# A change to a kernel

A Trainium2 kernel in raw Bass. Each change is traced through the code before it is run; then its result is given, and at the end why.

## The inputs

From the reference program:

~~~python
kernel_name = 'mk_recurrent_d1_jaxref_r4_9e49bf'
~~~

The reference program's inputs, by name, type and shape:

~~~text
L0_attn_hidden_states: float32 [4, 512, 512]
L0_attn_slope_rate: float32 [16, 1, 1]
L0_attn_w_qkv: float32 [6144, 512]
L0_attn_w_gate: float32 [2048, 512]
L0_attn_w_out: float32 [512, 2048]
L0_attn_norm_w: float32 [2048]
L0_ffn_router_weight: float32 [64, 512]
L0_ffn_router_bias: float32 [64]
L0_ffn_expert_bias: float32 [64, 512]
~~~

## The kernel

This version passes the check below. Parts that the changes do not touch are left out, as marked.

~~~python
from contextlib import ExitStack
import concourse.bass as bass
from concourse import mybir
from concourse.alu_op_type import AluOpType as ALU
F32 = mybir.dt.float32
F32R = mybir.dt.float32r
ACT = mybir.ActivationFunctionType
AX = mybir.AxisListType
P = 128
NBATCH, SEQ, HID = 4, 512, 512
NHEAD, HD = 16, 128
CH = 128
NCH = SEQ // CH
KC = HID // P
PAIRS = NHEAD // 2
NEXP, TOPK = 64, 8
VR = 2 * HD + NEXP
LN_EPS, RMS_EPS = 1e-5, 1e-6
FILLS = 8
LAST_FILLS = 10
LAST = PAIRS - 1
POOL_TILES = (0, 2)
def lightning_block(nc: bass.Bass, x, wqk, wv, wg, wo, slope, norm_w, router_w, router_b, expert_b,
# ... lines 24 to 26 left out
    with ExitStack() as ctx:
        def sb(name, shape, dt=F32):
            return ctx.enter_context(nc.sbuf_tensor(name, shape, dt))
        def sem(name):
            return ctx.enter_context(nc.semaphore(name))
        xt_hi = sb("xt_hi", [P, KC, NBATCH * SEQ], F32R)
        xt_lo = sb("xt_lo", [P, KC, NBATCH * SEQ], F32R)
        acc = sb("acc", [P, NBATCH, NCH, HID])
# ... lines 35 to 66 left out
        NEG_SLOPE, KEY_DECAY, BLOCK_DECAY = range(3)
# ... lines 68 to 87 left out
        def bank(name):
            return ctx.enter_context(nc.psum_tensor(name, [P, 512], F32))
# ... lines 90 to 93 left out
        head_ps = bank("head_ps")
# ... lines 95 to 97 left out
        last_out_ps = (proj_ps[1], head_ps, score_ps, kv_ps)
        def xt_bank(b, k):
            return (out_ps + [score_ps, kv_ps])[k] if b == 0 else out_ps[k % 2]
# ... lines 101 to 123 left out
        proj_done, proj_taken = sem("proj_done"), sem("proj_taken")
# ... lines 125 to 129 left out
        head_done, gated_set = sem("head_done"), sem("gated_set")
        gate_h, gate_l = sem("gate_h"), sem("gate_l")
        square_set, square_used = sem("square_set"), sem("square_used")
# ... lines 133 to 139 left out
        FFN_STEPS = 10
        LN_STEPS = NCH + 5
        RMS_STEPS = 5
        def fills_before(step, last):
            return FILLS * step + (LAST_FILLS - FILLS) * (step - NBATCH * LAST if last else 0)
        def residual(n):
            return (k_t if n >= NBATCH * NCH - 2 else res_row)[:, n % 2, :]
        block = ctx.enter_context(nc.Block())
        @block.sync
        def _(sp):
            for c in range(NCH):
                sp.dma_start(acc[:, 0, c, :], x_t[0][:, c, :]).then_inc(x0_in[c], 16)
            sp.dma_start(land_a[:, :], wqk[0]).then_inc(wqk_in, 16)
            sp.dma_start(tab[:, :, :], tables).then_inc(const_in, 16)
            sp.dma_start(cols[:, :], columns).then_inc(const_in, 16)
            sp.dma_start(slopes[:, :], slope).then_inc(const_in, 16)
            sp.dma_start(norms[:, :], norm_w).then_inc(const_in, 16)
            sp.dma_start(land_v[:, :], wv[0]).then_inc(wv_in, 16)
            for b in range(1, NBATCH):
                sp.dma_start(acc[:, b, :, :], x_t[b]).then_inc(x_in[b], 16)
            sp.dma_start(router_row, router_w).then_inc(ffn_const_in, 16)
            sp.dma_start(router_bias[:, :], router_b).then_inc(ffn_const_in, 16)
            for half in range(2):
                sp.dma_start(expert_row[half * NEXP:(half + 1) * NEXP, :], expert_b).then_inc(ffn_const_in, 16)
            def load_gate_out(pair):
                sp.wait_ge(wqk_l, pair + 1)
                sp.dma_start(land_a[:, 0:1024], wg[pair]).then_inc(wg_in, 16)
                sp.dma_start(land_a[:, 1024:2048], wo[pair]).then_inc(wo_in, 16)
            load_gate_out(0)
            with sp.Fori(1, PAIRS) as pair:
                sp.wait_ge(wv_l, pair)
                sp.dma_start(land_v[:, :], wv[pair]).then_inc(wv_in, 16)
                sp.wait_ge(wg_l, pair)
                sp.wait_ge(wo_l, pair)
                sp.dma_start(land_a[:, :], wqk[pair]).then_inc(wqk_in, 16)
                load_gate_out(pair)
            def load_res(b, c):
                n = b * NCH + c
                if n >= NBATCH * NCH - 2:
                    sp.wait_ge(score_done, 2 * NBATCH * PAIRS)
                    dst = k_t[:, n % 2, :]
                else:
                    dst = res_row[:, n % 2, :]
                    if n >= 2:
                        sp.wait_ge(summed, n - 1)
                    else:
                        sp.wait_ge(wv_l, PAIRS)
                sp.dma_start(dst, x_t[b][:, c, :]).then_inc(res_in[n % 2], 16)
            sp.wait_ge(wg_l, PAIRS)
            sp.wait_ge(wo_l, PAIRS)
            sp.dma_start(ffn_row, x_t[0]).then_inc(ffn_in, 16)
            load_res(0, 0)
            load_res(0, 1)
            for b in range(NBATCH):
                for c in range(NCH):
                    n = b * NCH + c
                    if b == NBATCH - 1 and c in POOL_TILES:
                        sp.wait_ge(pool_summed, POOL_TILES.index(c) + 1)
                    else:
                        sp.wait_ge(summed, n + 1 - (sum(t < c for t in POOL_TILES) if b == NBATCH - 1 else 0))
                    sp.dma_start(out_t[b][:, c, :], acc[:, b, c, :]).then_inc(stored, 16)
                    if n + 2 < NBATCH * NCH - 2:
                        load_res((n + 2) // NCH, (n + 2) % NCH)
                if b + 1 < NBATCH:
                    sp.dma_start(ffn_row, x_t[b + 1]).then_inc(ffn_in, 16)
                if b == NBATCH - 2:
                    load_res(NBATCH - 1, 2)
                    load_res(NBATCH - 1, 3)
            sp.wait_ge(stored, 16 * NBATCH * NCH)
        @block.tensor
        def _(pe):
            def product(dst, w_hi, w_lo, m_hi, m_lo, first, last):
                pe.matmul(dst, w_hi, m_hi, start=first, stop=False)
                pe.matmul(dst, w_hi, m_lo, start=False, stop=False)
                return pe.matmul(dst, w_lo, m_hi, start=False, stop=last)
            def turn_rows(b, chunks):
                for k in chunks:
# ... lines 217 to 221 left out
                    for c in range(NCH):
                        if k == 0:
                            pe.wait_ge(ln_row, NCH * b + c + 1)
                        last = pe.transpose(xt_bank(b, k)[:, c * P:(c + 1) * P],
                                            acc[:, b, c, k * P:(k + 1) * P], ident)
                    last.then_inc(xt_turned, 1)
            def free_bank(base, fill, first):
                if not (first and fill < 2):
                    pe.wait_ge(proj_taken, base + fill - 1)
                return proj_ps[fill % 2]
            def project(base, b, fill, w_hi, w_lo, first, by_chunk=False):
                ps = free_bank(base, fill, first)
                for k in range(KC):
                    if by_chunk:
                        pe.wait_ge(xt_l, KC * b + k + 1)
                    cols_b = slice(b * SEQ, (b + 1) * SEQ)
                    last = product(ps[:, :], w_hi[:, k, :], w_lo[:, k, :], xt_hi[:, k, cols_b],
                                   xt_lo[:, k, cols_b], k == 0, k == KC - 1)
                last.then_inc(proj_done, 1)
            def project_v(base, b, half):
                ps = free_bank(base, 4 + half, False)
                for i in range(2):
                    tok = b * SEQ + (2 * half + i) * P
                    for k in range(KC):
                        last = product(ps[:, i * 256:(i + 1) * 256], xt_hi[:, k, tok:tok + P],
                                       xt_lo[:, k, tok:tok + P], wv_hi[:, k, 0:2 * HD],
                                       wv_lo[:, k, 0:2 * HD], k == 0, k == KC - 1)
                last.then_inc(proj_done, 1)
            def project_v_logits(base, b, tile):
                ps = free_bank(base, 4 + tile, False)
                tok = b * SEQ + tile * P
                for k in range(KC):
                    last = product(ps[:, 0:VR], xt_hi[:, k, tok:tok + P], xt_lo[:, k, tok:tok + P],
                                   wv_hi[:, k, :], wv_lo[:, k, :], k == 0, k == KC - 1)
                last.then_inc(proj_done, 1)
# ... lines 257 to 269 left out
            def kv_products(step, v_taken, h, first):
                pe.wait_ge(k_row_set, 2 * step + h + 1)
                pe.wait_ge(proj_taken, v_taken)
                if not (first and h == 0):
                    pe.wait_ge(state_set, (NCH - 1) * (2 * step + h))
                for c in range(NCH - 1):
                    last = pe.matmul(kv_ps[:, c * HD:(c + 1) * HD], k_row[:, h, c, :],
                                     v_row[:, c, h * HD:(h + 1) * HD], start=True, stop=True)
                last.then_inc(kv_done, 1)
            def head_output(step, h, first, ps=head_ps):
                pe.wait_ge(probs_set, 2 * step + h + 1)
                pe.wait_ge(q_decayed, 2 * step + h + 1)
                pe.wait_ge(state_set, (NCH - 1) * (2 * step + h + 1))
                if not (first and h == 0) and ps is head_ps:
                    pe.wait_ge(square_set, 2 * step + h)
                for c in range(NCH):
                    at = slice(c * CH, (c + 1) * CH)
                    last = pe.matmul(ps[:, at], v_row[:, c, h * HD:(h + 1) * HD], probs[:, h, c, :],
                                     start=True, stop=c == 0)
                    if c:
                        last = pe.matmul(ps[:, at], state[:, c - 1, :], q_t[:, h, at],
                                         start=False, stop=True)
                last.then_inc(head_done, 1)
            def output_projection(step, pair_after, first):
                pe.wait_ge(gate_l, 2 * step + 2)
                pe.wait_ge(wo_l, pair_after)
                for c in range(NCH):
                    if not (first and c < 2):
                        pe.wait_ge(acc_set, NCH * step + c - 1)
                    at = slice(c * P, (c + 1) * P)
                    for h in range(2):
                        last = product(out_ps[c % 2][:, :], gate_hi[:, h, at], gate_lo[:, h, at],
                                       wo_hi[:, h, :], wo_lo[:, h, :], h == 0, h == 1)
                    last.then_inc(out_done, 1)
            def last_projection(c, h):
                step = NBATCH * PAIRS - 1
                pe.wait_ge(gate_l, 2 * step + h + 1)
                if h == 0 and c == 0:
# ... lines 308 to 312 left out
                at = slice(c * P, (c + 1) * P)
                last = product(last_out_ps[c][:, :], gate_hi[:, h, at], gate_lo[:, h, at], wo_hi[:, h, :],
                               wo_lo[:, h, :], h == 0, h == 1)
                if h == 1:
                    last.then_inc(out_done, 1)
            def turn_top(b):
                pe.wait_ge(ffn_step, FFN_STEPS * (b + 1))
                for c in range(NCH):
                    last = pe.transpose(turn_ps[:, c * P:(c + 1) * P],
                                        top_parts[:, c, :, :].rearrange("p s e -> p (s e)").bitcast(F32), ident)
                last.then_inc(top_turned, 1)
            def bias_product(c, ps):
                pe.matmul(ps[:, :], top_t[:, c, :], expert_hi[:, :], start=True, stop=False)
                pe.matmul(ps[:, :], top_t[:, c, :], expert_lo[:, :], start=False, stop=True).then_inc(bias_done, 1)
            def bias_products(b, tiles):
                pe.wait_ge(top_set, b + 1)
                for c in tiles:
                    if c >= 2:
                        pe.wait_ge(ffn_sum, NCH * b + c - 1)
                    else:
                        pe.wait_ge(acc_set, NCH * (NBATCH * LAST + b))
                    bias_product(c, out_ps[c % 2])
            def sum_squares(b):
                pe.wait_ge(square_used, 2 * (NBATCH * LAST + b + 1))
                pe.wait_ge(top_set, b + 1)
                for c in range(NCH):
                    tok = b * SEQ + c * P
                    last = pe.matmul(turn_ps[:, c:c + 1], acc_sq[:, tok:tok + P], cols[:, 1:2],
                                     start=True, stop=True)
                last.then_inc(rms_done, 1)
            def step_of(pair, b, peel_first=False, peel_last=False):
                step = NBATCH * pair + b
                first = peel_first and b == 0
                base = fills_before(step, peel_last)
                gate = (LAST_FILLS if peel_last else FILLS) - 2
                if b == 0 and not first:
                    pe.wait_ge(wqk_l, pair + 1)
                if first:
                    pe.wait_ge(first_l, 1)
                project(base, b, 0, wqk_hi[:, 0], wqk_lo[:, 0], first, by_chunk=peel_first)
                if peel_last and b:
                    bias_products(b - 1, (0, 1))
                if not first:
                    head_output(step - 1, 1, False)
                if first:
                    pe.wait_ge(wqk_l, 1)
                project(base, b, 1, wqk_hi[:, 1], wqk_lo[:, 1], first)
                if peel_last and b:
                    bias_products(b - 1, (2, 3))
                project(base, b, 2, wqk_hi[:, 2], wqk_lo[:, 2], first)
                if peel_last and b:
                    sum_squares(b - 1)
                if not first:
                    if peel_last and b:
                        pe.wait_ge(ffn_sum, NCH * b)
                    output_projection(step - 1, pair if b == 0 else pair + 1, first=peel_first and b == 1)
                if peel_last and b:
                    pe.wait_ge(rms_root, b)
                turn_and_score(step, base, 0, first)
                project(base, b, 3, wqk_hi[:, 3], wqk_lo[:, 3], first)
                if b == 0:
                    pe.wait_ge(wv_l, pair + 1)
                if peel_last:
                    if b == 0:
                        pe.wait_ge(ffn_const_l, 2)
                    project_v_logits(base, b, 0)
                    project_v_logits(base, b, 1)
                    turn_and_score(step, base, 1, first)
                    project_v_logits(base, b, 2)
                    project_v_logits(base, b, 3)
                else:
                    project_v(base, b, 0)
                    turn_and_score(step, base, 1, first)
                    project_v(base, b, 1)
                if b == 0:
                    pe.wait_ge(wg_l, pair + 1)
                project(base, b, gate, wg_hi[:, 0], wg_lo[:, 0], first)
                turn_next = peel_first and b + 1 < NBATCH
                if turn_next:
                    turn_rows(b + 1, (0, 1))
                kv_products(step, base + gate, 0, first)
                project(base, b, gate + 1, wg_hi[:, 1], wg_lo[:, 1], first)
                if turn_next:
                    turn_rows(b + 1, (2, 3))
                kv_products(step, base + gate, 1, first)
                head_output(step, 0, first)
                if peel_last:
                    turn_top(b)
# ... lines 401 to 407 left out
            for b in range(NBATCH):
                step_of(LAST, b, peel_last=True)
            pe.wait_ge(proj_taken, fills_before(NBATCH * PAIRS, True) - 1)
            head_output(NBATCH * PAIRS - 1, 1, False, ps=last_head_ps)
            pe.wait_ge(top_set, NBATCH)
            for c in range(NCH):
                if c == 2:
                    pe.wait_ge(acc_set, NCH * (NBATCH * PAIRS - 1))
                bias_product(c, last_bias_ps[c])
            pe.wait_ge(wo_l, PAIRS)
            last_projection(0, 0)
            last_projection(1, 0)
# ... lines 420 to 426 left out
        def _(act):
            def decays(pair):
                act.wait_ge(cols_set, pair + 1)
                for h in range(2):
                    head = pair_cols[:, h, NEG_SLOPE:NEG_SLOPE + 1]
                    act.activation(decay[:, h, 0, :], lag, ACT.Exp, scale=head)
                    last = act.activation(decay[:, h, 1, :], query_pos, ACT.Exp, scale=head)
                last.then_inc(decay_exp, 1)
            def split_hi(src, hi, arrived, done, pair):
                act.wait_ge(arrived, 16 * (pair + 1))
                act.activation(hi, src, ACT.Copy).then_inc(done, 1)
            def first_part(lo, hi):
                act.wait_ge(wqk_in, 16)
                return act.activation(wqk_hi[:, lo:hi, :, :].rearrange("p a k o -> p (a k o)"),
                                      land_a[:, lo * KC * HD:hi * KC * HD], ACT.Copy)
            def wqk_part(pair):
                split_hi(land_a[:, :], wqk_hi[:, :, :, :].rearrange("p a k o -> p (a k o)"), wqk_in, wqk_h, pair)
            def wv_part(pair):
                split_hi(land_v[:, :].rearrange("p (k o) -> p k o", k=KC), wv_hi[:, :, 0:2 * HD], wv_in, wv_h, pair)
            def wg_part(pair):
                split_hi(land_a[:, 0:1024], wg_hi[:, :, :, :].rearrange("p a k o -> p (a k o)"), wg_in, wg_h, pair)
            def wo_part(pair):
                split_hi(land_a[:, 1024:2048], wo_hi[:, :, :].rearrange("p a f -> p (a f)"), wo_in, wo_h, pair)
            def root_std(b):
                act.wait_ge(ln_stat, LN_STEPS * b + NCH)
                act.activation(newton[:, 0, :], mean_var[:, NCH * b:NCH * (b + 1), 1], ACT.Sqrt,
                               bias=eps[:, 0:1]).then_inc(ln_std, 1)
            def xt_hi_part(b, chunks):
                for k in chunks:
                    n = KC * b + k
                    act.wait_ge(xt_turned, n + 1)
                    act.activation(xt_hi[:, k, b * SEQ:(b + 1) * SEQ], xt_bank(b, k)[:, :],
                                   ACT.Copy).then_inc(xt_h, 1)
            def take(base, fill, dst, func, scale=1.0):
                act.wait_ge(proj_done, base + fill + 1)
                act.activation(dst, proj_ps[fill % 2][:, :], func, scale=scale).then_inc(proj_taken, 1)
            def take_v_logits(base, b, tile):
                act.wait_ge(proj_done, base + 4 + tile + 1)
                ps = proj_ps[tile % 2]
                if b:
                    act.wait_ge(ffn_step, FFN_STEPS * b)
                act.activation(score[:, tile, :], ps[:, 2 * HD:VR], ACT.Copy).then_inc(logit_taken, 1)
                act.activation(v_row[:, tile, :], ps[:, 0:2 * HD], ACT.Silu).then_inc(proj_taken, 1)
            def take_k_rows(pair, step, h, first):
                act.wait_ge(turn_done, 2 * step + h + 1)
                if not first:
                    act.wait_ge(kv_done, 2 * step + h - 1)
                act.activation(k_row[:, h, :, :].rearrange("p c d -> p (c d)"), turn_ps[:, 0:(NCH - 1) * HD],
                               ACT.Copy, scale=pair_cols[:, h, KEY_DECAY:KEY_DECAY + 1]).then_inc(k_row_set, 1)
            def gated_hi(step, h, pair, first, ps=head_ps):
                act.wait_ge(gated_set, 2 * step + h + 1)
                if not (first and h == 0):
                    act.wait_ge(square_used, 2 * step + h)
                act.activation(square[:, :], ps[:, :], ACT.Square).then_inc(square_set, 1)
                if not first:
                    act.wait_ge(out_done, NCH * step)
                act.wait_ge(norm_set, pair + 1)
                act.activation(gate_hi[:, h, :], gated[:, h, :], ACT.Copy,
                               scale=pair_norm[:, h:h + 1]).then_inc(gate_h, 1)
            def exp_scores(b):
                act.wait_ge(ffn_step, FFN_STEPS * b + 3)
                act.activation(score[:, :, :], score[:, :, :], ACT.Exp).then_inc(score_exp, 1)
            def silu_ffn(b, tiles):
                for c in tiles:
                    act.wait_ge(ffn_sum, NCH * b + c + 1)
                    act.activation(ffn_row[:, c, :], ffn_row[:, c, :], ACT.Silu).then_inc(ffn_silu, 1)
            def root_rms(b):
                act.wait_ge(rms_done, b + 1)
                if b:
                    act.wait_ge(rms_step, RMS_STEPS * b)
                act.activation(rms[:, :], turn_ps[:, 0:NCH], ACT.Sqrt, bias=eps[:, 1:2],
                               scale=1.0 / (NHEAD * HD))
                act.activation(rms_base[:, :], turn_ps[:, 0:NCH], ACT.Identity, bias=eps[:, 1:2],
                               scale=1.0 / (NHEAD * HD)).then_inc(rms_root, 1)
            def step_of(pair, b, peel_first=False, peel_last=False):
                step = NBATCH * pair + b
                first = peel_first and b == 0
                last_first = peel_first and b == 1
                base = fills_before(step, peel_last)
                gate = (LAST_FILLS if peel_last else FILLS) - 2
                for h in range(2):
                    if not first:
                        act.wait_ge(head_done, 2 * step + h - 1)
                    if not (first and h == 1):
                        take(base, 2 * h, q_t[:, h, :], ACT.Silu)
                    if h == 0 and not first:
                        gated_hi(step - 1, 1, pair if b else pair - 1, last_first)
                    if first and h == 1:
                        wv_part(0)
                        act.wait_ge(ffn_const_in, 64)
                        act.activation(wv_hi[:, :, 2 * HD:VR], router_row, ACT.Copy).then_inc(ffn_const_h, 1)
                        act.activation(expert_hi[:, :], expert_row, ACT.Copy).then_inc(ffn_const_h, 1)
                        wg_part(0)
                        take(base, 2, q_t[:, 1, :], ACT.Silu)
                    if h == 1:
                        if peel_last and b:
                            silu_ffn(b - 1, (2, 3))
                            root_rms(b - 1)
                        if b == 0 and not first:
                            act.wait_ge(proj_done, FILLS * step)
                            wg_part(pair)
                        take_k_rows(pair, step, 0, first)
                    if not first:
                        act.wait_ge(score_done, 2 * step + h - 1)
                    take(base, 2 * h + 1, k_t[:, h, :], ACT.Silu)
                    if h == 0 and peel_last and b:
                        silu_ffn(b - 1, (0, 1))
                if first:
                    wo_part(0)
                if peel_first and b + 1 < NBATCH:
                    root_std(b + 1)
                if b == 0 and not first:
                    act.wait_ge(out_done, NCH * step)
                    wo_part(pair)
                if not first:
                    act.wait_ge(head_done, 2 * step)
                if peel_last:
                    take_v_logits(base, b, 0)
                    take_v_logits(base, b, 1)
                    take_k_rows(pair, step, 1, first)
                    take_v_logits(base, b, 2)
                    take_v_logits(base, b, 3)
                    exp_scores(b)
                else:
                    take(base, 4, v_row[:, 0:2, :].rearrange("p c d -> p (c d)"), ACT.Silu)
                    take_k_rows(pair, step, 1, first)
                    take(base, 5, v_row[:, 2:4, :].rearrange("p c d -> p (c d)"), ACT.Silu)
                if b == NBATCH - 1 and not peel_last:
                    act.wait_ge(proj_done, FILLS * step + 6)
                    wqk_part(pair + 1)
                    wv_part(pair + 1)
                if first:
                    act.wait_ge(ffn_const_l, 2)
                else:
                    act.wait_ge(gate_l, 2 * step - 1)
                take(base, gate, gated[:, 0, :], ACT.Tanh, 0.5)
                if peel_first and b + 1 < NBATCH:
                    xt_hi_part(b + 1, (0, 1))
                if not first:
                    act.wait_ge(gate_l, 2 * step)
                take(base, gate + 1, gated[:, 1, :], ACT.Tanh, 0.5)
                if peel_first and b + 1 < NBATCH:
                    xt_hi_part(b + 1, (2, 3))
                gated_hi(step, 0, pair, first)
                if b == NBATCH - 1 and not peel_last:
                    act.wait_ge(probs_set, 2 * step + 2)
                    act.wait_ge(q_decayed, 2 * step + 2)
                    decays(pair + 1)
            act.wait_ge(eps_set, 2)
            act.preload_act_table(ACT.Sqrt)
            root_std(0)
            first_part(0, 1).then_inc(first_h, 1)
            first_part(1, 4).then_inc(wqk_h, 1)
            xt_hi_part(0, range(KC))
            act.wait_ge(setup_v, 2)
            act.activation(key_decay, key_decay, ACT.Exp).then_inc(setup_a, 1)
            act.activation(block_decay, neg_slope, ACT.Exp, scale=float(CH)).then_inc(setup_a, 1)
            decays(0)
            for b in range(NBATCH):
                step_of(0, b, peel_first=True)
            with act.Fori(1, LAST) as pair:
                for b in range(NBATCH):
                    step_of(pair, b)
            for b in range(NBATCH):
                step_of(LAST, b, peel_last=True)
            gated_hi(NBATCH * PAIRS - 1, 1, LAST, False, ps=last_head_ps)
            silu_ffn(NBATCH - 1, range(NCH))
            root_rms(NBATCH - 1)
        @block.gpsimd
        def _(pool):
            pool.memset(eps[:, 0:1], LN_EPS).then_inc(eps_set, 1)
            pool.memset(eps[:, 1:2], RMS_EPS).then_inc(eps_set, 1)
            pool.memset(acc_sq[:, :], 0.0).then_inc(sq_zeroed, 1)
            pool.wait_ge(sq_zeroed, 1)
            def mask_decay(pair):
                pool.wait_ge(decay_exp, pair + 1)
                for h in range(2):
                    last = pool.tensor_tensor(decay[:, h, 0, :], decay[:, h, 0, :], mask, ALU.mult)
                last.then_inc(decay_set, 1)
            def step_of(pair, b, peel_first=False):
                step = NBATCH * pair + b
                if b == 0:
                    mask_decay(pair)
                cols_b = acc_sq[:, b * SEQ:(b + 1) * SEQ]
                for h in range(2):
                    pool.wait_ge(square_set, 2 * step + h + 1)
                    if not (peel_first and b == 0 and h == 0):
                        pool.wait_ge(square_used, 2 * step + h)
                    pool.tensor_tensor(cols_b, cols_b, square[:, :], ALU.add).then_inc(square_used, 1)
            pool.wait_ge(const_in, 64)
            for b in range(NBATCH):
                step_of(0, b, peel_first=True)
            with pool.Fori(1, PAIRS) as pair:
                for b in range(NBATCH):
                    step_of(pair, b)
            for i, c in enumerate(POOL_TILES):
                n = NCH * (NBATCH - 1) + c
                pool.wait_ge(scaled, n + 1)
                pool.wait_ge(res_in[n % 2], 16 * (n // 2 + 1))
                dst = acc[:, NBATCH - 1, c, :]
                pool.tensor_tensor(dst, dst, residual(n), ALU.add).then_inc(pool_summed, 1)
        @block.vector
        def _(dve):
            def split_lo(src, hi, lo, hi_done, done, pair):
                dve.wait_ge(hi_done, pair + 1)
                dve.tensor_tensor(lo, src, hi.bitcast(F32), ALU.subtract).then_inc(done, 1)
            def first_part(lo, hi):
                return dve.tensor_tensor(wqk_lo[:, lo:hi, :, :].rearrange("p a k o -> p (a k o)"),
                                         land_a[:, lo * KC * HD:hi * KC * HD],
                                         wqk_hi[:, lo:hi, :, :].rearrange("p a k o -> p (a k o)").bitcast(F32),
                                         ALU.subtract)
            def wqk_part(pair):
                split_lo(land_a[:, :], wqk_hi[:, :, :, :].rearrange("p a k o -> p (a k o)"),
                         wqk_lo[:, :, :, :].rearrange("p a k o -> p (a k o)"), wqk_h, wqk_l, pair)
            def wv_part(pair):
                split_lo(land_v[:, :].rearrange("p (k o) -> p k o", k=KC), wv_hi[:, :, 0:2 * HD],
                         wv_lo[:, :, 0:2 * HD], wv_h, wv_l, pair)
            def wg_part(pair):
                split_lo(land_a[:, 0:1024], wg_hi[:, :, :, :].rearrange("p a k o -> p (a k o)"),
                         wg_lo[:, :, :, :].rearrange("p a k o -> p (a k o)"), wg_h, wg_l, pair)
            def wo_part(pair):
                split_lo(land_a[:, 1024:2048], wo_hi[:, :, :].rearrange("p a f -> p (a f)"),
                         wo_lo[:, :, :].rearrange("p a f -> p (a f)"), wo_h, wo_l, pair)
            def refine(dst, root, base, spare, done, at):
                dve.reciprocal(dst, root).then_inc(done, 1)
                dve.wait_ge(done, at + 1)
                dve.tensor_tensor(spare, dst, dst, ALU.mult).then_inc(done, 1)
                dve.wait_ge(done, at + 2)
                dve.tensor_tensor(spare, spare, base, ALU.mult).then_inc(done, 1)
                dve.wait_ge(done, at + 3)
                dve.tensor_scalar(spare, spare, -0.5, 1.5, ALU.mult, ALU.add).then_inc(done, 1)
                dve.wait_ge(done, at + 4)
                dve.tensor_tensor(dst, dst, spare, ALU.mult).then_inc(done, 1)
                dve.wait_ge(done, at + 5)
            def normalise(b):
# ... lines 662 to 665 left out
                for c in range(NCH):
                    if b == 0:
                        dve.wait_ge(x0_in[c], 16)
                    dve.bn_stats(stats[:, c, :], acc[:, b, c, :]).then_inc(stats_in, 1)
                dve.wait_ge(stats_in, NCH * (b + 1))
                for c in range(NCH):
# ... lines 672 to 679 left out
                for c in range(NCH):
                    n = NCH * b + c
                    dve.tensor_scalar(acc[:, b, c, :], acc[:, b, c, :], mean_var[:, n, 0:1], rstd[:, n:n + 1],
                                      ALU.subtract, ALU.mult).then_inc(ln_row, 1)
            def xt_lo_part(b, chunks):
                for k in chunks:
                    n = KC * b + k
                    dve.wait_ge(xt_h, n + 1)
                    at = slice(b * SEQ, (b + 1) * SEQ)
                    dve.tensor_tensor(xt_lo[:, k, at], xt_bank(b, k)[:, :], xt_hi[:, k, at].bitcast(F32),
                                      ALU.subtract).then_inc(xt_l, 1)
            def add_output(step, b, first, tiles=range(NCH), banks=(out_ps[0], out_ps[1]) * 2):
                for c in tiles:
                    dve.wait_ge(out_done, NCH * step + c + 1)
                    dst = acc[:, b, c, :]
                    if first:
                        dve.tensor_copy(dst, banks[c][:, :]).then_inc(acc_set, 1)
                    else:
                        dve.wait_ge(acc_set, NCH * step + c - 3)
                        dve.tensor_tensor(dst, dst, banks[c][:, :], ALU.add).then_inc(acc_set, 1)
            def decay_scores(pair, step, h, first):
                dve.wait_ge(score_done, 2 * step + h + 1)
                if not first:
                    dve.wait_ge(head_done, 2 * step + h - 1)
                shape = [P, NCH, CH]
                dve.tensor_tensor(probs[:, h, :, :], score_ps[:, :].rearrange("p (c m) -> p c m", c=NCH),
                                  decay[:, h, 0, :].unsqueeze(1).broadcast_to(shape), ALU.mult).then_inc(probs_set, 1)
                late = q_t[:, h, CH:SEQ].rearrange("p (c m) -> p c m", m=CH)
                dve.tensor_tensor(late, late, decay[:, h, 1, :].unsqueeze(1).broadcast_to([P, NCH - 1, CH]),
                                  ALU.mult).then_inc(q_decayed, 1)
            def states(pair, step, h, first):
                dve.wait_ge(kv_done, 2 * step + h + 1)
                if not (first and h == 0):
                    dve.wait_ge(head_done, 2 * step + h)
                at = (NCH - 1) * (2 * step + h)
                dve.tensor_copy(state[:, 0, :], kv_ps[:, 0:HD]).then_inc(state_set, 1)
                for c in range(1, NCH - 1):
                    dve.wait_ge(state_set, at + c)
                    dve.scalar_tensor_tensor(state[:, c, :], state[:, c - 1, :],
                                             pair_cols[:, h, BLOCK_DECAY:BLOCK_DECAY + 1],
                                             kv_ps[:, c * HD:(c + 1) * HD], ALU.mult, ALU.add).then_inc(state_set, 1)
            def gate_head(step, taken, h, ps=head_ps):
                dve.wait_ge(head_done, 2 * step + h + 1)
                dve.wait_ge(proj_taken, taken)
                dve.scalar_tensor_tensor(gated[:, h, :], gated[:, h, :], 1.0, ps[:, :], ALU.add,
                                         ALU.mult).then_inc(gated_set, 1)
            def gate_split(step, h, first):
                dve.wait_ge(gate_h, 2 * step + h + 1)
                if not first:
                    dve.wait_ge(out_done, NCH * step)
                dve.scalar_tensor_tensor(gate_lo[:, h, :], gated[:, h, :], pair_norm[:, h:h + 1],
                                         gate_hi[:, h, :].bitcast(F32), ALU.mult, ALU.subtract).then_inc(gate_l, 1)
# ... lines 732 to 749 left out
                dve.tensor_reduce(total, score[:, :, :], op=ALU.add, axis=AX.X).then_inc(ffn_step, 1)
                dve.wait_ge(ffn_step, at + 4)
                for c in range(NCH):
                    dve.match_replace(rest[:, c, :], top[:, c, :], score[:, c, :], 0.0)
                dve.reciprocal(whole, total).then_inc(ffn_step, 1)
            def top_weights(b):
                at = FFN_STEPS * b
                whole = ffn_small[:, 2, :]
                dve.wait_ge(ffn_step, at + 5)
                dve.tensor_tensor(rest[:, :, :], score[:, :, :], rest[:, :, :], ALU.subtract).then_inc(ffn_step, 1)
                dve.wait_ge(ffn_step, at + 6)
                dve.tensor_tensor(rest[:, :, :], rest[:, :, :], whole.unsqueeze(2).broadcast_to([P, NCH, NEXP]),
                                  ALU.mult).then_inc(ffn_step, 1)
                dve.wait_ge(ffn_step, at + 7)
                dve.tensor_reduce(ffn_small[:, 3, :], rest[:, :, :], op=ALU.add, axis=AX.X).then_inc(ffn_step, 1)
                if b:
                    dve.wait_ge(top_turned, b)
                dve.tensor_copy(top_parts[:, :, 0, :], rest[:, :, :]).then_inc(ffn_step, 1)
                dve.wait_ge(ffn_step, at + 9)
                dve.tensor_tensor(top_parts[:, :, 1, :], rest[:, :, :], top_parts[:, :, 0, :].bitcast(F32),
                                  ALU.subtract).then_inc(ffn_step, 1)
            def ffn_rows(b):
                dve.wait_ge(ffn_in, 16 * (b + 1))
                for c in range(NCH):
                    n = NCH * b + c
                    dve.tensor_scalar(ffn_row[:, c, :], ffn_row[:, c, :], mean_var[:, n, 0:1], rstd[:, n:n + 1],
                                      ALU.subtract, ALU.mult).then_inc(ffn_xn, 1)
            def take_top(b):
                dve.wait_ge(top_turned, b + 1)
                if b:
                    dve.wait_ge(bias_done, NCH * b)
                dve.tensor_copy(top_t[:, :, :].rearrange("e c t -> e (c t)"), turn_ps[:, :]).then_inc(top_set, 1)
            def sum_ffn(b, tiles, banks=(out_ps[0], out_ps[1]) * 2):
                dve.wait_ge(ffn_step, FFN_STEPS * (b + 1))
                for c in tiles:
                    n = NCH * b + c
                    dve.wait_ge(bias_done, n + 1)
                    dve.wait_ge(ffn_xn, n + 1)
                    dve.scalar_tensor_tensor(ffn_row[:, c, :], ffn_row[:, c, :], ffn_small[:, 3, c:c + 1],
                                             banks[c][:, :], ALU.mult, ALU.add).then_inc(ffn_sum, 1)
            def rms_scale(b):
                dve.wait_ge(rms_root, b + 1)
                refine(ffn_small[:, 0, :], rms[:, :], rms_base[:, :], ffn_small[:, 1, :], rms_step, RMS_STEPS * b)
            def finish(b, c):
                n = NCH * b + c
                dst = acc[:, b, c, :]
                dve.wait_ge(ffn_silu, n + 1)
                dve.wait_ge(acc_set, NCH * (NBATCH * LAST + b) + c + 1)
                dve.scalar_tensor_tensor(dst, dst, ffn_small[:, 0, c:c + 1], ffn_row[:, c, :], ALU.mult,
                                         ALU.mult).then_inc(scaled, 1)
                if b == NBATCH - 1 and c in POOL_TILES:
                    return
                dve.wait_ge(scaled, n + 1)
                dve.wait_ge(res_in[n % 2], 16 * (n // 2 + 1))
                dve.tensor_tensor(dst, dst, residual(n), ALU.add).then_inc(summed, 1)
            def step_of(pair, b, peel_first=False, peel_last=False):
                step = NBATCH * pair + b
                first = peel_first and b == 0
                last_first = peel_first and b == 1
                base = fills_before(step, peel_last)
                if peel_last and b:
                    sum_ffn(b - 1, (0, 1))
                if not first:
                    gate_head(step - 1, base, 1)
                    gate_split(step - 1, 1, last_first)
                    if b == 0:
                        take_norm(pair)
                    if peel_last and b:
                        sum_ffn(b - 1, (2, 3))
                    add_output(step - 1, (b - 1) % NBATCH, peel_first)
                    if peel_last and b:
                        rms_scale(b - 1)
                if peel_first and b == NBATCH - 1:
                    dve.wait_ge(xt_turned, KC * NBATCH)
                    dve.memset(acc[:, b, :, :], 0.0).then_inc(acc_zeroed, 1)
                    dve.wait_ge(acc_zeroed, 1)
                if first:
                    wv_part(0)
                    dve.wait_ge(ffn_const_h, 2)
                    dve.tensor_tensor(wv_lo[:, :, 2 * HD:VR], router_row, wv_hi[:, :, 2 * HD:VR].bitcast(F32),
                                      ALU.subtract).then_inc(ffn_const_l, 1)
                    dve.tensor_tensor(expert_lo[:, :], expert_row, expert_hi[:, :].bitcast(F32),
                                      ALU.subtract).then_inc(ffn_const_l, 1)
                if b == 0:
                    wg_part(pair)
                if b == 0:
                    dve.wait_ge(decay_set, pair + 1)
                decay_scores(pair, step, 0, first)
                if peel_last and b:
                    for c in range(NCH):
                        finish(b - 1, c)
                if b == 0:
                    wo_part(pair)
                if peel_first and b + 1 < NBATCH:
                    normalise(b + 1)
                decay_scores(pair, step, 1, first)
                if peel_last:
                    largest_scores(b)
                if b == NBATCH - 1 and not peel_last:
                    wqk_part(pair + 1)
                if peel_first and b + 1 < NBATCH:
                    xt_lo_part(b + 1, (0, 1))
                states(pair, step, 0, first)
                if peel_last:
                    top_weights(b)
                if b == NBATCH - 1 and not peel_last:
                    wv_part(pair + 1)
                if peel_first and b + 1 < NBATCH:
                    xt_lo_part(b + 1, (2, 3))
                states(pair, step, 1, first)
                if b == NBATCH - 1 and not peel_last:
                    take_cols(pair + 1)
                gate_head(step, base + (LAST_FILLS if peel_last else FILLS) - 1, 0)
                if peel_last:
                    take_top(b)
                    ffn_rows(b)
                gate_split(step, 0, first)
            def take_cols(pair):
                if isinstance(pair, int) and pair == 0:
                    dve.wait_ge(setup_a, 2)
                else:
                    dve.wait_ge(k_row_set, 2 * NBATCH * pair)
                    dve.wait_ge(state_set, 2 * (NCH - 1) * NBATCH * pair)
                dve.tensor_copy(pair_cols[:, :, :], all_cols[:, bass.ds(2 * pair, 2), :]).then_inc(cols_set, 1)
            def take_norm(pair):
                if not (isinstance(pair, int) and pair == 0):
                    dve.wait_ge(gate_l, 2 * NBATCH * pair)
                dve.tensor_copy(pair_norm[:, :], half_norm[:, bass.ds(2 * pair, 2)]).then_inc(norm_set, 1)
            normalise(0)
            dve.wait_ge(first_h, 1)
            first_part(0, 1).then_inc(first_l, 1)
            xt_lo_part(0, range(KC))
            dve.wait_ge(wqk_h, 1)
            first_part(1, 4).then_inc(wqk_l, 1)
            dve.wait_ge(const_in, 64)
            dve.tensor_scalar(neg_slope, slopes[:, :], -1.0, None, ALU.mult).then_inc(setup_v, 1)
            dve.wait_ge(setup_v, 1)
            dve.tensor_scalar(key_decay, neg_slope, cols[:, 0:1], None, ALU.mult).then_inc(setup_v, 1)
            dve.tensor_scalar(half_norm[:, :], norms[:, :], 0.5, None, ALU.mult).then_inc(setup_v, 1)
            dve.wait_ge(setup_v, 3)
            take_cols(0)
            take_norm(0)
            for b in range(NBATCH):
                step_of(0, b, peel_first=True)
            with dve.Fori(1, LAST) as pair:
                for b in range(NBATCH):
                    step_of(pair, b)
            for b in range(NBATCH):
                step_of(LAST, b, peel_last=True)
            gate_head(NBATCH * PAIRS - 1, fills_before(NBATCH * PAIRS, True), 1, ps=last_head_ps)
            sum_ffn(NBATCH - 1, (0, 1), last_bias_ps)
            gate_split(NBATCH * PAIRS - 1, 1, False)
            sum_ffn(NBATCH - 1, (2, 3), last_bias_ps)
            add_output(NBATCH * PAIRS - 1, NBATCH - 1, False, (0,), last_out_ps)
            rms_scale(NBATCH - 1)
            for c in range(NCH):
                finish(NBATCH - 1, c)
                if c + 1 < NCH:
                    add_output(NBATCH * PAIRS - 1, NBATCH - 1, False, (c + 1,), last_out_ps)
def kernel(L0_attn_hidden_states, L0_attn_slope_rate, L0_attn_w_qkv, L0_attn_w_gate, L0_attn_w_out,
           L0_attn_norm_w, L0_ffn_router_weight, L0_ffn_router_bias, L0_ffn_expert_bias):
    import numpy as np
    import concourse.bacc as bacc
    from concourse.bass_utils import run_bass_kernel_spmd
    f32 = np.float32
    tok = NBATCH * SEQ
    qkv = np.asarray(L0_attn_w_qkv).reshape(PAIRS, 2, 3, HD, KC, P)
    gate = np.asarray(L0_attn_w_gate).reshape(PAIRS, 2, HD, KC, P)
    w_out = np.asarray(L0_attn_w_out).reshape(HID, PAIRS, 2, HD)
    n = np.arange(P)[:, None]
    m = np.arange(CH)[None, :]
    arrays = {
        "x": np.asarray(L0_attn_hidden_states).reshape(tok, HID),
        "wqk": qkv[:, :, 0:2].transpose(0, 5, 1, 2, 4, 3).reshape(PAIRS, P, 4 * KC * HD),
        "wv": qkv[:, :, 2].transpose(0, 4, 3, 1, 2).reshape(PAIRS, P, KC * 2 * HD),
        "wg": gate.transpose(0, 4, 1, 3, 2).reshape(PAIRS, P, 2 * KC * HD),
        "wo": w_out.transpose(1, 3, 2, 0).reshape(PAIRS, P, 2 * HID),
        "slope": np.repeat(np.asarray(L0_attn_slope_rate).reshape(1, NHEAD), P, axis=0),
        "norm_w": np.asarray(L0_attn_norm_w).reshape(NHEAD, HD).T,
        "router_w": np.asarray(L0_ffn_router_weight).reshape(NEXP, KC, P).transpose(2, 1, 0),
        "router_b": np.repeat(np.asarray(L0_ffn_router_bias).reshape(1, NEXP), P, axis=0),
        "expert_b": np.asarray(L0_ffn_expert_bias),
        "tables": np.stack([np.eye(P), np.maximum(m - n, 0), m >= n, m + 1 + 0 * n], axis=1).astype(f32),
        "columns": np.concatenate([CH - 1 - n, np.ones((P, 1))], axis=1).astype(f32),
    }
    arrays = {k: np.ascontiguousarray(v) for k, v in arrays.items()}
    nc = bacc.Bacc("TRN2", target_bir_lowering=False, num_devices=1)
    args = [nc.dram_tensor(k + "_dram", v.shape, mybir.dt.from_np(v.dtype), kind="ExternalInput").ap()
            for k, v in arrays.items()]
    out = nc.dram_tensor("out_dram", (tok, HID), F32, kind="ExternalOutput").ap()
    lightning_block(nc, *args, out)
    got = run_bass_kernel_spmd(nc, [{k + "_dram": v for k, v in arrays.items()}], core_ids=[0])
    return got.results[0]["out_dram"].reshape(NBATCH, SEQ, HID)
~~~

## The check

Each version is built for the chip and then run in the instruction-level simulator with its race detector on. The run must end, and the outputs must be finite and agree with the reference within bounds. A version can fail by a data race, a semaphore race, a deadlock, NaN or inf, wrong values, a read of memory that it has not written, or a refusal by the build. The simulator fills memory that was never written with NaN and refuses most reads of bytes that still belong to an earlier tile.

## Change 1, to the kernel above

~~~diff
--- before.py
+++ after.py
@@ -474,13 +474,18 @@
                 act.activation(k_row[:, h, :, :].rearrange("p c d -> p (c d)"), turn_ps[:, 0:(NCH - 1) * HD],
                                ACT.Copy, scale=pair_cols[:, h, KEY_DECAY:KEY_DECAY + 1]).then_inc(k_row_set, 1)
             def gated_hi(step, h, pair, first, ps=head_ps):
-                act.wait_ge(gated_set, 2 * step + h + 1)
+                if ps is head_ps:
+                    act.wait_ge(gated_set, 2 * step + h + 1)
+                else:
+                    act.wait_ge(head_done, 2 * step + h + 1)
                 if not (first and h == 0):
                     act.wait_ge(square_used, 2 * step + h)
                 act.activation(square[:, :], ps[:, :], ACT.Square).then_inc(square_set, 1)
                 if not first:
                     act.wait_ge(out_done, NCH * step)
                 act.wait_ge(norm_set, pair + 1)
+                if ps is not head_ps:
+                    act.wait_ge(gated_set, 2 * step + h + 1)
                 act.activation(gate_hi[:, h, :], gated[:, h, :], ACT.Copy,
                                scale=pair_norm[:, h:h + 1]).then_inc(gate_h, 1)
             def exp_scores(b):
@@ -567,6 +572,8 @@
                 take(base, gate + 1, gated[:, 1, :], ACT.Tanh, 0.5)
                 if peel_first and b + 1 < NBATCH:
                     xt_hi_part(b + 1, (2, 3))
+                if peel_last and b == NBATCH - 1:
+                    act.preload_act_table(ACT.Sqrt)
                 gated_hi(step, 0, pair, first)
                 if b == NBATCH - 1 and not peel_last:
                     act.wait_ge(probs_set, 2 * step + 2)
@@ -590,8 +597,8 @@
             for b in range(NBATCH):
                 step_of(LAST, b, peel_last=True)
             gated_hi(NBATCH * PAIRS - 1, 1, LAST, False, ps=last_head_ps)
+            root_rms(NBATCH - 1)
             silu_ffn(NBATCH - 1, range(NCH))
-            root_rms(NBATCH - 1)
         @block.gpsimd
         def _(pool):
             pool.memset(eps[:, 0:1], LN_EPS).then_inc(eps_set, 1)
@@ -768,9 +775,9 @@
                 dve.wait_ge(ffn_step, at + 9)
                 dve.tensor_tensor(top_parts[:, :, 1, :], rest[:, :, :], top_parts[:, :, 0, :].bitcast(F32),
                                   ALU.subtract).then_inc(ffn_step, 1)
-            def ffn_rows(b):
+            def ffn_rows(b, tiles):
                 dve.wait_ge(ffn_in, 16 * (b + 1))
-                for c in range(NCH):
+                for c in tiles:
                     n = NCH * b + c
                     dve.tensor_scalar(ffn_row[:, c, :], ffn_row[:, c, :], mean_var[:, n, 0:1], rstd[:, n:n + 1],
                                       ALU.subtract, ALU.mult).then_inc(ffn_xn, 1)
@@ -790,15 +797,16 @@
             def rms_scale(b):
                 dve.wait_ge(rms_root, b + 1)
                 refine(ffn_small[:, 0, :], rms[:, :], rms_base[:, :], ffn_small[:, 1, :], rms_step, RMS_STEPS * b)
-            def finish(b, c):
+            def scale_tile(b, c):
                 n = NCH * b + c
                 dst = acc[:, b, c, :]
                 dve.wait_ge(ffn_silu, n + 1)
                 dve.wait_ge(acc_set, NCH * (NBATCH * LAST + b) + c + 1)
                 dve.scalar_tensor_tensor(dst, dst, ffn_small[:, 0, c:c + 1], ffn_row[:, c, :], ALU.mult,
                                          ALU.mult).then_inc(scaled, 1)
-                if b == NBATCH - 1 and c in POOL_TILES:
-                    return
+            def add_x(b, c):
+                n = NCH * b + c
+                dst = acc[:, b, c, :]
                 dve.wait_ge(scaled, n + 1)
                 dve.wait_ge(res_in[n % 2], 16 * (n // 2 + 1))
                 dve.tensor_tensor(dst, dst, residual(n), ALU.add).then_inc(summed, 1)
@@ -837,7 +845,8 @@
                 decay_scores(pair, step, 0, first)
                 if peel_last and b:
                     for c in range(NCH):
-                        finish(b - 1, c)
+                        scale_tile(b - 1, c)
+                        add_x(b - 1, c)
                 if b == 0:
                     wo_part(pair)
                 if peel_first and b + 1 < NBATCH:
@@ -852,6 +861,7 @@
                 states(pair, step, 0, first)
                 if peel_last:
                     top_weights(b)
+                    ffn_rows(b, (0, 1, 2))
                 if b == NBATCH - 1 and not peel_last:
                     wv_part(pair + 1)
                 if peel_first and b + 1 < NBATCH:
@@ -862,7 +872,7 @@
                 gate_head(step, base + (LAST_FILLS if peel_last else FILLS) - 1, 0)
                 if peel_last:
                     take_top(b)
-                    ffn_rows(b)
+                    ffn_rows(b, (3,))
                 gate_split(step, 0, first)
             def take_cols(pair):
                 if isinstance(pair, int) and pair == 0:
@@ -900,12 +910,17 @@
             sum_ffn(NBATCH - 1, (0, 1), last_bias_ps)
             gate_split(NBATCH * PAIRS - 1, 1, False)
             sum_ffn(NBATCH - 1, (2, 3), last_bias_ps)
-            add_output(NBATCH * PAIRS - 1, NBATCH - 1, False, (0,), last_out_ps)
             rms_scale(NBATCH - 1)
-            for c in range(NCH):
-                finish(NBATCH - 1, c)
-                if c + 1 < NCH:
-                    add_output(NBATCH * PAIRS - 1, NBATCH - 1, False, (c + 1,), last_out_ps)
+            last_add, last_batch = NBATCH * PAIRS - 1, NBATCH - 1
+            add_output(last_add, last_batch, False, (0, 1), last_out_ps)
+            scale_tile(last_batch, 0)
+            scale_tile(last_batch, 1)
+            add_output(last_add, last_batch, False, (2,), last_out_ps)
+            scale_tile(last_batch, 2)
+            add_x(last_batch, 1)
+            add_output(last_add, last_batch, False, (3,), last_out_ps)
+            scale_tile(last_batch, 3)
+            add_x(last_batch, 3)
 def kernel(L0_attn_hidden_states, L0_attn_slope_rate, L0_attn_w_qkv, L0_attn_w_gate, L0_attn_w_out,
            L0_attn_norm_w, L0_ffn_router_weight, L0_ffn_router_bias, L0_ffn_expert_bias):
     import numpy as np
~~~

### Trace

1. The diff, hunk by hunk.
   - ACT `gated_hi`: when `ps` is not `head_ps` (only the last call), Square waits on `head_done` instead of `gated_set`. The `gated_set` wait moves below Square, ahead of the `gate_hi` copy.
   - ACT `step_of`: `preload_act_table(ACT.Sqrt)` before `gated_hi(step, 0, ...)` in the last step.
   - ACT tail: `root_rms(3)` moves ahead of `silu_ffn(3, ...)`.
   - DVE `ffn_rows` takes `tiles`. Tiles 0..2 run after `top_weights`, tile 3 at the old place.
   - DVE `finish` is split into `scale_tile` and `add_x`.
   - DVE tail: order of `add_output`, `rms_scale`, `scale_tile` and `add_x` changes. The banks in `last_out_ps` and the semaphores `acc_set`, `scaled`, `summed` are involved.

2. `ffn_rows(b, (0, 1, 2))` moved earlier: is `ffn_row` loaded, and is the previous batch done with it?
   - The function still opens with `dve.wait_ge(ffn_in, 16 * (b + 1))`.
   - For b = 0 the load follows `wg_l` and `wo_l` at PAIRS = 8. DVE runs `wg_part` and `wo_part` of pair 7 earlier in this same step, so the wait can be met.
   - For b = 1 SP issues the load after the `summed` values 1..4. DVE issues `scale_tile(0, c)` and `add_x(0, c)` before `decay_scores(..., 1, ...)`, which precedes the new place.
   - For b = 3 the load is issued after `summed` reaches 12, and in program order ahead of `load_res(3, 2)`, whose `score_done` wait of 64 therefore cannot hold it back.
   - Each `add_x` waits `scaled`, so the old reads of `ffn_row` have finished before the DMA overwrites it. No cycle appears.

3. Does `ffn_xn` still count correctly?
   - For b = 2 the increments are tiles 0, 1, 2, giving 9, 10, 11, then tile 3 giving 12. The order on DVE is unchanged.
   - `sum_ffn` waits `n + 1`, and the second call of `ffn_rows` passes its `ffn_in` wait at once.
   - The `mean_var` and `rstd` inputs date from pair 0. This closes.

4. `scale_tile` and `add_x` within the steps: for batches 0..2 the pair runs as `finish` did. The early return applied only to batch 3, where the tail names `add_x` for tiles 1 and 3 alone, matching `POOL_TILES = (0, 2)`.

5. The tail's semaphore values, with batch 3 and n = 12..15.
   - `add_output` for step 31 waits `out_done` at 125, 126, 127, 128 and `acc_set` at 121..124. Its increments give 125..128 in tile order.
   - `scale_tile` c waits `acc_set` at 125 + c. Tiles 0 and 1 follow `add_output(..., (0, 1), ...)`, and tiles 2 and 3 each follow their own.
   - `scaled` rises 13, 14, 15, 16. Pool waits 13 and 15; `add_x` waits 14 and 16.
   - `summed` ends 13, then 14. SP waits `13 + 1 - 1 = 13` for tile 1 and `15 + 1 - 2 = 14` for tile 3.
   - Residuals use `res_in[n % 2]` with unchanged counts. All of these values are reachable.

6. Does `root_rms` before `silu_ffn` make a cycle?
   - `root_rms(3)` waits `rms_done` at 4 and `rms_step` at 15. The latter came from `rms_scale(2)` in the last peeled step.
   - `sum_squares(3)` needs `square_used` at 64, which Pool supplies after the last Square, and `top_set` at 4.
   - DVE reaches `rms_scale(3)` after `sum_ffn`, which does not need `ffn_silu`. `scale_tile` needs `ffn_silu`, which ACT supplies after `root_rms`.
   - The first `add_output` now follows `rms_scale`. PE would have to wait for `acc_set` 125 before its last `sum_squares` to close a cycle. `last_projection` is partly left out, and so is PE's tail after `last_projection(1, 0)`; the printed part shows no such wait.

7. The table preload: ACT issues it between Tanh and Square. It names no tile, and the start of the same engine's program uses the same call. Square, Copy, Sqrt and Identity follow. The Trainium skill's page "ScalarE: Activation LUTs" says a compiler pass puts a load before every activation that needs one, so the later Silu gets its table.

8. The last `gated_hi`, with step 31, h = 1: new wait `head_done` at 64, then `square_used` at 63, then Square reads `last_head_ps`.
   - Data dependence: PE's `head_output(..., ps=last_head_ps)` gives `head_done` 64 on its final matmul, so the bank's values are written.
   - `gate_hi` reads `gated[:, 1, :]`, and its wait on `gated_set` at 64 stands before it. DVE writes those bytes in `gate_head`, so this read is covered.
   - `square` reuse is guarded by `square_used` 63.

9. Who else touches that bank at the same time?
   - DVE's `gate_head(NBATCH * PAIRS - 1, ..., 1, ps=last_head_ps)` waits `head_done` at 64 and a `proj_taken` count from ACT's earlier Tanh takes. It then reads all 512 columns of the same bank on all partitions.
   - Before the change, Square waited `gated_set` at 64, which that DVE instruction raises on completion. The two reads were strictly ordered.
   - After it, both engines wait on the same increment. ACT's `square_used` 63 comes from Pool's work on the h = 0 square, not from `gate_head` for h = 1.
   - The other direction has no edge either: `gate_head` waits nothing that Square raises.

10. Can the two overlap in time, and does a read beside a read matter?
    - DVE must first pass `take_top`, one `ffn_rows` tile and `gate_split(step, 0)`. ACT must pass the h = 0 Square and copy. Both are short and concurrent with PE's last head matmuls, so no wait forces a gap.
    - The Trainium skill's page "PSUM — Partial Sum Buffer" states that ScalarE and VectorE on one bank × quadrant at once raise `PSUM_COLLISION`, reads against reads included, with wrong data in the colliding readers.
    - Both accesses cover four quadrants of one bank, so no quadrant separation helps.

11. Other users of `square_set`: its last value no longer implies that `gate_head` has read the bank. Head bank reuse through `square_set` in `head_output` concerns only `head_ps`, where the old wait is kept. Whether a left-out PE line waits on the last `square_set` is not visible.

12. Weighing: the `ffn_rows` move, the split of `finish`, the tail order and `root_rms` close on printed waits. The fault found is the removed order between ACT's Square and DVE's `gate_head` on `last_head_ps`, an unordered same-bank access by two engines. The doubt is whether the check counts a read against a read; if it counts only pairs with a write, this version would go through. The forecast is a PSUM bank conflict.

Verdict before the run: it fails with a data race (chance of passing: 45 in 100).

### Result

The version failed with a data race.

~~~text
PsumBankConflict: PSUM bank conflict (core 0): Activation READ(proj_ps0) and the earlier DVE READ(proj_ps0) both use PSUM bank 0, partitions 0-31, and nothing orders them: the earlier instruction is DVE instruction #857 and engine Activation is only synchronized with DVE instructions through #853.
Prior Instruction I-5275 : DVE TensorScalarPtr wait:S[proj_taken]>=264 out=[dt.float32@gated_set+512:[[1024, 128], [1, 512]]] in=[dt.float32@gated_set+512:[[1024, 128], [1, 512]], 1, dt.float32@proj_ps0_set:[[512, 128], [1, 512]]] op0=AluOpType.add reverse0=False op1=AluOpType.mult reverse1=False apply_transpose=False is_tensor_scalar_addr=False is_scalar_tensor_tensor=True is_tensor_tensor_scan=False negate_second_output=False  update:S[gated_set]++1
Current Instruction I-3925 : ACT Activation wait:S[square_used]>=63 out=[dt.float32@square_set:[[512, 128], [1, 512]]] in=[dt.float32@proj_ps0_set:[[512, 128], [1, 512]], 0, 1, 0] func=ActivationFunctionType.Square  update:S[square_set]++1
~~~

## Trying a fix

Step 9 found it: DVE's `proj_taken` 264 instruction, #857, is `gate_head` for step 31; Activation's `square_used` 63 instruction is Square; both read `proj_ps0`, synchronized only through #853. Making that `gate_head` wait `square_set` 64 orders them and keeps Square's early start.

~~~diff
--- before.py
+++ after.py
@@ -728,4 +728,6 @@
             def gate_head(step, taken, h, ps=head_ps):
                 dve.wait_ge(head_done, 2 * step + h + 1)
+                if ps is not head_ps:
+                    dve.wait_ge(square_set, 2 * step + h + 1)
                 dve.wait_ge(proj_taken, taken)
                 dve.scalar_tensor_tensor(gated[:, h, :], gated[:, h, :], 1.0, ps[:, :], ALU.add,
~~~

Square's completion raises `square_set` to 64, its last value, so the DVE read now follows it. Square needs `head_done` 64 and `square_used` 63, neither supplied by this `gate_head`; only the later copy waits `gated_set` 64, so no cycle appears. The remaining risk is a second fault in the reordered tail or a reuse of a bank in left-out PE lines, but the printed counts close. Chance of passing: 88 in 100.

The patched version passed the check.

The check found the two reads ordered and reported no second fault; the patched version was not run on a chip. The patch cures the fault: the two reads of the bank can no longer overlap, and Square still starts ahead of `gated_set`. It gives up the freedom of the last `gate_head` to start on `head_done` and `proj_taken` alone, since it now also follows Pool's h = 0 work through Square.

## Why change 1 failed

The rule is that ScalarE and VectorE may not touch one PSUM bank and quadrant at once, read against read included. The check applies it, and for the chip the Trainium skill's page "PSUM — Partial Sum Buffer" states it. Before the change, the `gated_set` wait ahead of Square kept the reads apart. By that page a chip would be harmed if they overlapped: `PSUM_COLLISION` and wrong data in the readers. Whether the two reads would in fact overlap on a chip was not tried.

The trace in hindsight. The forecast was right. Step 9 decided it with the missing edge in both directions, and step 10 added the read-against-read rule.

Recounted values agree: `out_done` 125 to 128, `acc_set` 121 to 124 as waits, `scaled` 13 to 16, `summed` 13 and 14.

The failing run settles the doubt in step 12: the check does count two reads. Steps 6 and 11 lean on PE lines that are left out and say so. The patched version keeps every line of the change, those traced in steps 2 to 7 included, and passed with them.

To carry over. When a wait is moved to let an engine start on its data sooner, check whether the old wait also kept two engines apart on one PSUM bank and quadrant, since even two unordered reads, one by ScalarE and one by VectorE, conflict there.
